# Causal mask moved from a TensorE matmul to a VectorE add, main-loop TensorE order changed, and the combine product rebuilt from split float32r parts

A Trainium2 kernel in raw Bass, reviewed for correctness before it was run.

## The reference

~~~python
import numpy as np
import jax
import jax.numpy as jnp
def _softmax(x, axis=-1):
    return jax.nn.softmax(x, axis=axis)
def _gelu(x):
    return jax.nn.gelu(x, approximate=True)
def _silu(x):
    return jax.nn.silu(x)
def _sigmoid(x):
    return jax.nn.sigmoid(x)
def _layernorm(x, axis=-1, eps=1e-05):
    m = jnp.mean(x, axis=axis, keepdims=True)
    v = jnp.var(x, axis=axis, keepdims=True)
    return (x - m) / jnp.sqrt(v + eps)
def _scatter_add(tgt, idx, src, axis=0):
    return tgt.at[idx].add(src)
def _segment_sum(src, seg, n):
    return jax.ops.segment_sum(src, seg, n)
kernel_name = 'mk_prb_d1_jaxref_r8_0a79ff'
def setup_inputs(seed: int=0):
    np.random.seed(seed)
    _w = jnp.asarray
    def _L0_attn_setup():
        import jax, jax.numpy as jnp
        import numpy as np
        D_MODEL = 128
        N_HEADS = 16
        D_HEAD = 64
        LAMBDA_INIT = 0.8
        key = jax.random.key(seed)
        ks = jax.random.split(key, 6)
        B, S = (2, 256)
        std = 0.02
        x = jax.random.normal(ks[0], (B, S, D_MODEL), dtype=jnp.float32)
        Wq = jax.random.normal(ks[1], (D_MODEL, 2 * N_HEADS * D_HEAD), dtype=jnp.float32) * std
        Wk = jax.random.normal(ks[2], (D_MODEL, 2 * N_HEADS * D_HEAD), dtype=jnp.float32) * std
        Wv = jax.random.normal(ks[3], (D_MODEL, 2 * N_HEADS * D_HEAD), dtype=jnp.float32) * std
        Wo = jax.random.normal(ks[4], (N_HEADS * D_HEAD, D_MODEL), dtype=jnp.float32) * std
        lq1 = jnp.zeros((D_HEAD,), dtype=jnp.float32)
        lk1 = jnp.zeros((D_HEAD,), dtype=jnp.float32)
        lq2 = jnp.zeros((D_HEAD,), dtype=jnp.float32)
        lk2 = jnp.zeros((D_HEAD,), dtype=jnp.float32)
        return {'x': x, 'Wq': Wq, 'Wk': Wk, 'Wv': Wv, 'Wo': Wo, 'lq1': lq1, 'lk1': lk1, 'lq2': lq2, 'lk2': lk2}
    _L0_attn_in = _L0_attn_setup()
    def _L0_ffn_setup():
        import jax, jax.numpy as jnp
        import numpy as np
        T, Z, D_DIM = (8, 256, 128)
        N_EXP, P_SLOT, H = (64, 32, 128)
        LN_EPS = 1e-05
        key = jax.random.key(seed)
        k = jax.random.split(key, 5)
        s = 0.02
        return {'x': jax.random.normal(k[0], (T, Z, D_DIM), dtype=jnp.float32), 'phi_w': jax.random.normal(k[1], (N_EXP * P_SLOT, D_DIM), dtype=jnp.float32) * s, 'phi_b': jax.random.normal(k[2], (N_EXP * P_SLOT,), dtype=jnp.float32) * s, 'expert_w': jax.random.normal(k[3], (N_EXP, D_DIM, H), dtype=jnp.float32) * s, 'expert_b': jax.random.normal(k[4], (N_EXP, H), dtype=jnp.float32) * s}
    _L0_ffn_in = _L0_ffn_setup()
    _d = {'L0_attn_x': _L0_attn_in['x'], 'L0_attn_Wq': _L0_attn_in['Wq'], 'L0_attn_Wk': _L0_attn_in['Wk'], 'L0_attn_Wv': _L0_attn_in['Wv'], 'L0_attn_Wo': _L0_attn_in['Wo'], 'L0_attn_lq1': _L0_attn_in['lq1'], 'L0_attn_lk1': _L0_attn_in['lk1'], 'L0_attn_lq2': _L0_attn_in['lq2'], 'L0_attn_lk2': _L0_attn_in['lk2'], 'L0_ffn_phi_w': _L0_ffn_in['phi_w'], 'L0_ffn_phi_b': _L0_ffn_in['phi_b'], 'L0_ffn_expert_w': _L0_ffn_in['expert_w'], 'L0_ffn_expert_b': _L0_ffn_in['expert_b']}
    _x0 = _d['L0_attn_x']
    _d['L0_attn_x'] = jax.random.normal(jax.random.fold_in(jax.random.key(seed), 1), (16, 256, 128), dtype=_x0.dtype)
    del _x0
    return _d
def reference(L0_attn_x, L0_attn_Wq, L0_attn_Wk, L0_attn_Wv, L0_attn_Wo, L0_attn_lq1, L0_attn_lk1, L0_attn_lq2, L0_attn_lk2, L0_ffn_phi_w, L0_ffn_phi_b, L0_ffn_expert_w, L0_ffn_expert_b):
    def _L0_attn_ref(x, Wq, Wk, Wv, Wo, lq1, lk1, lq2, lk2):
        import jax, jax.numpy as jnp
        import numpy as np
        D_MODEL = 128
        N_HEADS = 16
        D_HEAD = 64
        LAMBDA_INIT = 0.8
        B, S, D = x.shape
        h, dh = (N_HEADS, D_HEAD)
        q = (x @ Wq).reshape(B, S, 2, h, dh)
        k = (x @ Wk).reshape(B, S, 2, h, dh)
        v = (x @ Wv).reshape(B, S, 2, h, dh)
        q1, q2 = (q[:, :, 0], q[:, :, 1])
        k1, k2 = (k[:, :, 0], k[:, :, 1])
        v1, v2 = (v[:, :, 0], v[:, :, 1])
        scale = 1.0 / jnp.sqrt(jnp.asarray(dh, dtype=x.dtype))
        lam = jnp.exp(jnp.dot(lq1, lk1)) - jnp.exp(jnp.dot(lq2, lk2)) + LAMBDA_INIT
        causal = jnp.tril(jnp.ones((S, S), dtype=bool))
        neg_inf = jnp.asarray(-1e+30, dtype=x.dtype)
        s1 = jnp.einsum('bshd,bthd->bhst', q1, k1) * scale
        s2 = jnp.einsum('bshd,bthd->bhst', q2, k2) * scale
        s1 = jnp.where(causal, s1, neg_inf)
        s2 = jnp.where(causal, s2, neg_inf)
        a1 = jax.nn.softmax(s1, axis=-1)
        a2 = jax.nn.softmax(s2, axis=-1)
        o = jnp.einsum('bhst,bthd->bshd', a1, v1) - lam * jnp.einsum('bhst,bthd->bshd', a2, v2)
        o = o.reshape(B, S, h * dh) * (1.0 - LAMBDA_INIT)
        return o @ Wo
    def _L0_ffn_ref(x, phi_w, phi_b, expert_w, expert_b):
        import jax, jax.numpy as jnp
        import numpy as np
        T, Z, D_DIM = (8, 256, 128)
        N_EXP, P_SLOT, H = (64, 32, 128)
        LN_EPS = 1e-05
        t, z, d = x.shape
        n = expert_w.shape[0]
        p = phi_w.shape[0] // n
        logits = (jnp.einsum('tzd,ed->tze', x, phi_w) + phi_b).reshape(t, z, n, p)
        D = jax.nn.softmax(logits, axis=3)
        C = jax.nn.softmax(logits, axis=2)
        X_tilde = jnp.einsum('tznp,tzd->npd', D, x)
        X_tilde = jnp.clip(X_tilde, -33000.0, 65000.0)
        mu = jnp.mean(X_tilde, axis=-1, keepdims=True)
        var = jnp.mean(jnp.square(X_tilde - mu), axis=-1, keepdims=True)
        X_tilde = (X_tilde - mu) * jax.lax.rsqrt(var + LN_EPS)
        X_tilde = jnp.tanh(X_tilde)
        Y_tilde = jnp.einsum('npd,ndH->npH', X_tilde, expert_w) + expert_b[:, None, :]
        Y = jnp.einsum('tznp,npH->tzH', C, Y_tilde)
        return Y
    x = L0_attn_x
    xn = _layernorm(x, axis=-1)
    x = x + _L0_attn_ref(xn, L0_attn_Wq, L0_attn_Wk, L0_attn_Wv, L0_attn_Wo, L0_attn_lq1, L0_attn_lk1, L0_attn_lq2, L0_attn_lk2) + _L0_ffn_ref(xn, L0_ffn_phi_w, L0_ffn_phi_b, L0_ffn_expert_w, L0_ffn_expert_b)
    return x
_drawn_inputs = setup_inputs
def setup_inputs(seed=0):
    import zlib
    import numpy as np
    out = dict(_drawn_inputs(seed))
    spreads = {'L0_attn_lq1': (0.0, 2.0),
     'L0_attn_lk1': (0.0, 2.0),
     'L0_attn_lq2': (0.0, 0.8),
     'L0_attn_lk2': (0.0, 0.8)}
    factors = {'L0_attn_Wq': 8.0,
     'L0_attn_Wk': 8.0,
     'L0_attn_Wv': 8.0,
     'L0_attn_Wo': 8.0,
     'L0_ffn_phi_b': 64.0,
     'L0_ffn_phi_w': 8.0,
     'L0_ffn_expert_w': 8.0,
     'L0_ffn_expert_b': 55.394}
    for name, (base, spread) in spreads.items():
        noise = np.random.default_rng([zlib.crc32(name.encode()), seed]).standard_normal(out[name].shape)
        drawn = base * np.exp(spread * noise) if base else spread * noise
        out[name] = jnp.asarray(drawn.astype(out[name].dtype))
    for name, factor in factors.items():
        out[name] = (out[name] * factor).astype(out[name].dtype)
    return out
~~~

## The kernel before

This version passed the check below.

Parts that the change does not touch are left out, as marked.

~~~python
from contextlib import ExitStack
import numpy as np
import concourse.bass as bass
from concourse import mybir
from concourse.alu_op_type import AluOpType as ALU
F32 = mybir.dt.float32
F32R = mybir.dt.float32r
BF16 = mybir.dt.bfloat16
ACT = mybir.ActivationFunctionType
AX = mybir.AxisListType
P = 128
NB, S, D = 16, 256, 128
NT = NB * S
NTT = NT // P
DH = 64
NH = 16
NHH = 2 * NH
G = 4
NG = NHH // G
NPAIR = NB // 2
PT = 2 * S
NU = NG * NPAIR
NV = 2 * NU
NE, NP_, NS_ = 64, 32, 2048
NST = NS_ // P
BK = 512
LAMBDA_INIT = 0.8
OUT_SCALE = 1.0 - LAMBDA_INIT
SCORE_SCALE = DH ** -0.5
EPS = 1e-5
MASKED = -1e30
ITER = NTT
# ... lines 33 to 38 left out
def f32(ap):
    return ap.bitcast(F32)
def product3(pe, out, w_hi, w_lo, m_hi, m_lo, start=True, stop=True):
    pe.matmul(out, w_hi, m_hi, start=start, stop=False, skip_group_check=True)
    pe.matmul(out, w_hi, m_lo, start=False, stop=False, skip_group_check=True)
    return pe.matmul(out, w_lo, m_hi, start=False, stop=stop, skip_group_check=True)
def setup_phase(nc, env):
    NBANK = 6
    with ExitStack() as ctx:
        def sb(name, shape, dt=F32):
            return ctx.enter_context(nc.sbuf_tensor(name, shape, dt))
        def sem(name):
            return ctx.enter_context(nc.semaphore(name))
# ... lines 52 to 70 left out
        ps = ctx.enter_context(nc.psum_tensor("ps_setup", [P, NBANK, BK], F32))
        ps_b = ctx.enter_context(nc.psum_tensor("ps_phib", [P, BK], F32))
# ... lines 73 to 80 left out
        lam_step = sem("lam_step")
        lam_exp = sem("lam_exp")
        ab_stored = [sem(f"ab_stored{i}") for i in range(4)]
        xn_stored = sem("xn_stored")
        phib_done = sem("phib_done")
        phib_out = sem("phib_out")
        ident, identb, mask = env["ident"], env["identb"], env["mask"]
        xT, phiT = env["xT"], env["phiT"]
        ab_dram, xn_dram = env["ab_dram"], env["xn_dram"]
        jobs = [("phi", i) for i in range(4)] + [("x", i) for i in range(8)]
        jobs += [("wq", i) for i in range(4)] + [("wk", i) for i in range(4)] + [("A", i) for i in range(NG)]
        jobs += [("wv", i) for i in range(4)] + [("B", i) for i in range(NG)]
        SPLIT = ("phi", "x", "A", "B")
# ... lines 94 to 106 left out
        def _(sp):
# ... lines 108 to 119 left out
                             f32(stage[:, n % 4])).then_inc(ab_stored[n % 4], 16)
            for q in range(4):
                sp.wait_ge(ab_stored[q], 16 * len(ab_jobs) // 4)
            sp.wait_ge(xn_stored, 16)
        @block.gpsimd
        def _(pool):
            for t in (ident, identb):
                nc.gpsimd.memset(t[:], 0.0).then_inc(s_const, 1)
            nc.gpsimd.memset(mask[:], 0.0).then_inc(s_const, 1)
            pool.wait_ge(s_const, 3)
            for t in (ident, identb):
                nc.gpsimd.affine_select(out=t[:], in_=t[:], compare_op=ALU.not_equal, fill=1.0, base=0,
                                        pattern=[[-1, P]], channel_multiplier=1).then_inc(s_const, 1)
            nc.gpsimd.affine_select(out=mask[:], in_=mask[:], compare_op=ALU.is_ge, fill=MASKED, base=0,
                                    pattern=[[0, G], [-1, P]], channel_multiplier=1).then_inc(s_const, 1)
            nc.gpsimd.memset(env["o_acc"][:], 0.0)
            nc.gpsimd.memset(env["xt_acc"][:], 0.0)
            nsel = env["nsel_f"]
            nc.gpsimd.memset(nsel[:], 0.0).then_inc(s_const, 1)
            pool.wait_ge(s_const, 7)
            for n, base in enumerate((0, -NP_)):
                nc.gpsimd.affine_select(out=nsel[:], in_=nsel[:], compare_op=ALU.not_equal, fill=-1.0, base=base,
                                        pattern=[[0, P // NP_], [-1, NP_]], channel_multiplier=1).then_inc(s_const, 1)
                pool.wait_ge(s_const, 8 + n)
        @block.scalar
        def _(act):
            act.dma_start(wq[:], env["wq"]).then_inc(loaded["wq"], 16)
            act.dma_start(wk[:], env["wk"]).then_inc(loaded["wk"], 16)
            act.dma_start(phib_rows[:], env["phi_b"].rearrange("(t p) -> t p", p=P)).then_inc(loaded["phib"], 16)
            act.wait_ge(ln_step, 1)
            nc.scalar.activation(root[:], var[:], ACT.Sqrt).then_inc(var_root, 1)
            act.wait_ge(lam_step, 2)
            nc.scalar.activation(lexp[:], ldot[:], ACT.Exp).then_inc(lam_exp, 1)
            act.wait_ge(phib_done, 1)
            nc.scalar.activation(env["phibT"][:], ps_b[:, 0:NST], ACT.Copy).then_inc(phib_out, 1)
            for n, (kind, i) in enumerate(jobs):
                bank = ps[:, n % NBANK, :]
                act.wait_ge(job_done, n + 1)
                if kind in SPLIT:
# ... lines 159 to 161 left out
                    if kind == "A":
                        nc.scalar.activation(hi, bank, ACT.Copy, scale=SCORE_SCALE).then_inc(hi_out, 1)
                    elif kind == "B" and i < NG // 2:
                        nc.scalar.activation(hi, bank, ACT.Copy, scale=OUT_SCALE).then_inc(hi_out, 1)
                    elif kind == "B":
                        act.wait_ge(lam_step, 4)
                        nc.scalar.activation(hi, bank, ACT.Identity, scale=neg_lam[:]).then_inc(hi_out, 1)
                    else:
                        nc.scalar.activation(hi, bank, ACT.Copy).then_inc(hi_out, 1)
                else:
                    nc.scalar.activation(wT[kind][:, i * BK:(i + 1) * BK], bank, ACT.Copy).then_inc(hi_out, 1)
        @block.vector
        def _(dve):
# ... lines 175 to 180 left out
            dve.drain()
            nc.vector.tensor_scalar(var[:], mv[:, :, 1], EPS, None, ALU.add).then_inc(ln_step, 1)
            dve.wait_ge(var_root, 1)
            nc.vector.reciprocal(quot[:], root[:]).then_inc(ln_step, 1)
            dve.wait_ge(ln_step, 2)
            nc.vector.tensor_tensor(quot[:], quot[:], var[:], ALU.mult).then_inc(ln_step, 1)
            dve.wait_ge(ln_step, 3)
            nc.vector.tensor_tensor(quot[:], quot[:], root[:], ALU.add).then_inc(ln_step, 1)
            dve.wait_ge(ln_step, 4)
            nc.vector.tensor_scalar(quot[:], quot[:], 0.5, None, ALU.mult).then_inc(ln_step, 1)
# ... lines 191 to 199 left out
            dve.wait_ge(lam_step, 1)
            nc.vector.tensor_reduce(ldot[:], lprod[:], AX.X, ALU.add).then_inc(lam_step, 1)
            dve.wait_ge(lam_exp, 1)
            nc.vector.tensor_tensor(lam[:], lexp[:, 0:1], lexp[:, 1:2], ALU.subtract).then_inc(lam_step, 1)
            dve.wait_ge(lam_step, 3)
            nc.vector.tensor_scalar(neg_lam[:], lam[:], LAMBDA_INIT, -OUT_SCALE, ALU.add, ALU.mult).then_inc(lam_step, 1)
            dve.wait_ge(lam_step, 4)
            dve.wait_ge(s_const, 9)
            nc.vector.tensor_copy(env["nsel"][:], env["nsel_f"][:])
            for n, (kind, i) in enumerate(jobs):
                if kind not in SPLIT:
                    continue
                hi, lo = parts(kind, i)
                scale = {"A": SCORE_SCALE, "B": OUT_SCALE if i < NG // 2 else neg_lam[:]}.get(kind, 1.0)
                dve.wait_ge(hi_out, n + 1)
                nc.vector.scalar_tensor_tensor(out=lo, in0=ps[:, n % NBANK, :], scalar=scale, in1=f32(hi),
                                               op0=ALU.mult, op1=ALU.subtract).then_inc(lo_out, 1)
        @block.tensor
        def _(pe):
            pe.wait_ge(s_const, 6)
            pe.wait_ge(loaded["phib"], 16)
            pe.transpose(ps_b[:, 0:NST], phib_rows[:], ident[0:NST, 0:NST]).then_inc(phib_done, 1)
            need = {"phi": "phi", "wq": "wq", "wk": "wk", "wv": "wv", "B": "wo"}
            for n, (kind, i) in enumerate(jobs):
                if n >= NBANK:
                    pe.wait_ge(hi_out, n - NBANK + 1)
# ... lines 226 to 230 left out
                if kind in "AB" and i == 0:
                    pe.wait_ge(hi_out, at[("wk" if kind == "A" else "wv", 3)] + 1)
                for j in range(4):
                    out = ps[:, n % NBANK, j * P:(j + 1) * P]
# ... lines 235 to 253 left out
def main_phase(nc, env):
    with ExitStack() as ctx:
        def sb(name, shape, dt=F32):
            return ctx.enter_context(nc.sbuf_tensor(name, shape, dt))
        def psum(name, banks):
            return ctx.enter_context(nc.psum_tensor(name, [P, banks, BK], F32))
        def sem(name):
            return ctx.enter_context(nc.semaphore(name))
# ... lines 262 to 280 left out
        spare = sb("spare", [P, 1])
        ps_tu, ps_s, ps_t, ps_o = psum("ps_tu", 2), psum("ps_s", 3), psum("ps_t", 2), psum("ps_o", 1)
        xs_in = [sem("xs_in0"), sem("xs_in1")]
        a_in, b_in, fx_in, fxn_in, bias_in = (sem(n) for n in ("a_in", "b_in", "fx_in", "fxn_in", "bias_in"))
        tp_mm, u_mm, lg_mm, xt_mm, s_mm, t_mm, av_mm = (
            sem(n) for n in ("tp_mm", "u_mm", "lg_mm", "xt_mm", "s_mm", "t_mm", "av_mm"))
        tp_hi, tp_lo, u_out, lg_out, xt_out, t_out, o_out = (
            sem(n) for n in ("tp_hi", "tp_lo", "u_out", "lg_out", "xt_out", "t_out", "o_out"))
        max_done, exp_done, inv_done, norm_done = (sem(n) for n in ("max_done", "exp_done", "inv_done", "norm_done"))
        g_done, d_sub, d_exp, d_sum, d_inv, d_norm = (
            sem(n) for n in ("g_done", "d_sub", "d_exp", "d_sum", "d_inv", "d_norm"))
        m_done, c_sub, c_exp, c_sum = (sem(n) for n in ("m_done", "c_sub", "c_exp", "c_sum"))
        ident, identb, mask = env["ident"], env["identb"], env["mask"]
        xT, phiT, o_acc, xt_acc = env["xT"], env["phiT"], env["o_acc"], env["xt_acc"]
        m_all, c_all = env["m_all"], env["c_all"]
        ab_dram, xn_dram = env["ab_dram"], env["xn_dram"]
        block = ctx.enter_context(nc.Block())
        def run(eng, step):
            for it in range(3):
# ... lines 300 to 308 left out
        def _(sp):
            def load_xs(unit, q, pair):
                if not live(unit, NU):
                    return
                wait(sp, s_mm, 3 * (2 * (unit - 2) + 2))
                wait(sp, u_mm, 4 * (unit - 1))
                for h in range(2):
                    sp.dma_start(f32(xs[q][h][:]), f32(xT[h][:, bass.ds(pair * PT, PT)])).then_inc(xs_in[q], 16)
            def load_group(g, w, kind, count, s_in):
                wait(sp, count, G * NPAIR * g)
                for h in range(2):
                    sp.dma_start(f32(w[h][:]), ab_dram[kind, g, h]).then_inc(s_in, 16)
# ... lines 321 to 342 left out
            load_tile(0)
            sp.dma_start(bias[:], env["phi_b"].partition_broadcast(P)).then_inc(bias_in, 16)
            for it in range(per):
                iteration(it, it % per, 1 if it == per - 1 else None)
# ... lines 347 to 352 left out
        def _(pe):
            def transposes(v, q, ks):
                if ks[0] == 0:
                    pe.wait_ge(norm_done, v + 1)
                for k in ks:
                    n = 3 * v + k
# ... lines 359 to 369 left out
            def scores(v, j, unit, ks):
# ... lines 371 to 374 left out
                c0 = b * S
                for k in ks:
                    wait(pe, exp_done, 3 * (v - 1) + k + 1)
                    bank = ps_s[:, k, :]
                    if k == 0:
                        w, m = slice(c0, c0 + P), (slice(0, G), slice(c0, c0 + P))
                        masked, heads = bank.rearrange("p (h t) -> p h t", h=G), G
                        out = masked
                    else:
                        w, m = slice(c0 + P, c0 + S), (slice(2 * k - 2, 2 * k), slice(c0, c0 + S))
                        out = bank.rearrange("p (h t) -> p h t", h=2)
                        masked, heads = out[:, :, P:S], 2
                    product3(pe, out, xs[q][0][:, w], xs[q][1][:, w], tp[0][:, m[0], m[1]], tp[1][:, m[0], m[1]],
                             stop=False)
                    pe.matmul(masked, identb[:], mask[:, 0:heads, :], start=False, stop=True,
                              skip_group_check=True).then_inc(s_mm, 1)
            def logits(t, j):
                pe.wait_ge(fx_in, 32 * (t + 1))
                product3(pe, ps_tu[:, 0, :], fx[0][:], fx[1][:], phiT[0][:, j * BK:(j + 1) * BK],
                         phiT[1][:, j * BK:(j + 1) * BK]).then_inc(lg_mm, 1)
            def dispatch(t, j):
                if j == 0:
# ... lines 397 to 400 left out
                pe.matmul(ps_tu[:, 1, :], fxn[:], disp[:, bass.ds((t % 2) * NS_ + j * BK, BK)],
                          start=True, stop=True).then_inc(xt_mm, 1)
            def output(v, j, unit, part):
                b, q = j % 2, (j // 2) % 2
                if part == 0 and b == 0:
# ... lines 406 to 422 left out
            def make_tp(unit, q, g, jobs=range(G)):
                for i in jobs:
# ... lines 425 to 428 left out
                    product3(pe, ps_tu[:, i % 2, :], a_w[0][:, i * P:(i + 1) * P], a_w[1][:, i * P:(i + 1) * P],
                             xs[q][0][:], xs[q][1][:]).then_inc(tp_mm, 1)
            def make_u(unit, q, g, jobs=range(4)):
                for i in jobs:
# ... lines 433 to 437 left out
            state = {}
            def ring_free(i, unit, tp):
                if i == 0:
                    wait(pe, lg_out, state["lg"])
# ... lines 442 to 448 left out
            def step(it, j):
# ... lines 450 to 464 left out
                    logits(it, j)
                if live(it - 2, NTT):
                    dispatch(it - 2, j)
                state["lg"] = 4 * it + j + 1 if live(it, NTT) else 4 * NTT
                state["xt"] = 4 * (it - 2) + j + 1 if live(it - 2, NTT) else 0
                for part in range(2):
                    if live(v - 2, NV):
                        output(v - 2, (j + 2) % 4, unit - 1, part)
                    two = (2 * part, 2 * part + 1)
                    if j % 2 == 1 and live(unit + 1, NU):
                        make_tp(unit + 1, (j // 2 + 1) % 2, (2 * it + j // 2 + 1) // NPAIR, two)
                    if j % 2 == 0 and live(unit, NU):
                        make_u(unit, (j // 2) % 2, (2 * it + j // 2) // NPAIR, two)
            state["lg"] = state["xt"] = 0
            make_tp(0, 0, 0)
            run(pe, step)
        @block.scalar
        def _(act):
            def transposed_out(v, q):
                if live(v, NV):
                    for k in range(3):
                        act.wait_ge(t_mm, 3 * v + k + 1)
                        wait(act, av_mm, v)
                        nc.scalar.activation(pT[:, k, :], ps_t[:, (q + k) % 2, :], ACT.Copy).then_inc(t_out, 1)
            def softmax_exp(v, j):
                q = j % 2
                wait(act, t_mm, 3 * (v - 1))
                for k in range(3):
                    act.wait_ge(max_done, 3 * v + k + 1)
                    if k == 0:
                        wait(act, inv_done, v - 1)
                    for i in range(G if k == 0 else 2):
                        h = i if k == 0 else 2 * (k - 1) + i
# ... lines 498 to 500 left out
                        ins = nc.scalar.activation(dst, ps_s[:, k, i * width:(i + 1) * width], ACT.Exp,
                                                   bias=neg_max[:, q, c:c + 1], accum_out=total[:, q, c:c + 1])
                    ins.then_inc(exp_done, 1)
            def step(it, j):
                v = 4 * it + j
# ... lines 506 to 511 left out
                for part in range(2):
                    half = bass.ds(((it - 1) % 2) * NS_ + part * NS_ // 2, NS_ // 2)
                    if j == 1 and live(it - 1, NTT):
                        act.wait_ge(d_sub, it)
                        nc.scalar.activation(disp[:, half], disp[:, half], ACT.Exp).then_inc(d_exp, 1)
                    if j == 2 and live(it - 1, NTT):
                        act.wait_ge(c_sub, it)
                        nc.scalar.activation(logit[:, half], logit[:, half], ACT.Exp).then_inc(c_exp, 1)
                    two = (2 * part, 2 * part + 1)
                    if j % 2 == 1 and live(unit + 1, NU):
# ... lines 522 to 527 left out
            def take_tp(unit, jobs=range(G)):
                wait(act, s_mm, 6 * unit)
                for i in jobs:
                    act.wait_ge(tp_mm, G * unit + i + 1)
                    nc.scalar.activation(tp[0][:, i, :], ps_tu[:, i % 2, :], ACT.Copy).then_inc(tp_hi, 1)
            take_tp(0)
            run(act, step)
        @block.vector
        def _(dve):
            def bank_max(v, j):
                q = j % 2
                for k in range(3):
                    dve.wait_ge(s_mm, 3 * v + k + 1)
                    if k == 0:
                        wait(dve, exp_done, 3 * (v - 1))
                    heads = G if k == 0 else 2
                    c = 0 if k == 0 else G + 2 * (k - 1)
                    nc.vector.tensor_reduce(neg_max[:, q, c:c + heads],
                                            ps_s[:, k, :].rearrange("p (h t) -> p h t", h=heads),
                                            AX.X, ALU.max, negate=True).then_inc(max_done, 1)
            def take_tp_lo(unit):
                for i in range(G):
                    dve.wait_ge(tp_hi, G * unit + i + 1)
                    nc.vector.tensor_tensor(tp[1][:, i, :], ps_tu[:, i % 2, :], f32(tp[0][:, i, :]),
                                            ALU.subtract).then_inc(tp_lo, 1)
            def step(it, j):
                v = 4 * it + j
                unit = 2 * it + j // 2
                t = it - 1
                if j % 2 == 0 and live(unit - 2, NU):
                    dve.wait_ge(av_mm, 2 * (unit - 1))
                    wait(dve, o_out, unit - 2)
                    o = o_acc[:, bass.ds(((unit - 2) % NPAIR) * PT, PT)]
                    nc.vector.tensor_tensor(o, ps_o[:, 0, :], o, ALU.add).then_inc(o_out, 1)
                if live(v, NV):
                    bank_max(v, j)
                if live(it, NTT):
# ... lines 565 to 569 left out
                    nc.vector.tensor_tensor(logit[:, bass.ds((it % 2) * NS_ + j * BK, BK)], ps_tu[:, 0, :],
                                            bias[:, j * BK:(j + 1) * BK], ALU.add).then_inc(lg_out, 1)
                if live(it - 2, NTT):
                    dve.wait_ge(xt_mm, 4 * (it - 2) + j + 1)
                    wait(dve, xt_out, 4 * (it - 3) + j + 1)
                    acc = xt_acc[:, j * BK:(j + 1) * BK]
                    nc.vector.tensor_tensor(acc, ps_tu[:, 1, :], acc, ALU.add).then_inc(xt_out, 1)
                if live(v, NV):
                    dve.wait_ge(exp_done, 3 * v + 3)
                    wait(dve, norm_done, v - 1)
                    nc.vector.reciprocal(inv[:, j % 2, :], total[:, j % 2, :]).then_inc(inv_done, 1)
                if j % 2 == 1 and live(unit + 1, NU):
                    take_tp_lo(unit + 1)
                if live(t, NTT):
# ... lines 584 to 587 left out
                    if j == 0:
# ... lines 589 to 593 left out
                        nc.vector.tensor_tensor(dt_e, lt_e, gmax[:].unsqueeze(2).to_broadcast([P, NE, NP_]),
                                                ALU.subtract).then_inc(d_sub, 1)
                    if j == 1:
                        nc.vector.tensor_reduce(m_all[:, bass.ds(t * NP_, NP_)],
                                                lt.rearrange("p (e s) -> p s e", s=NP_), AX.X,
                                                ALU.max).then_inc(m_done, 1)
                    if j == 2:
                        dve.wait_ge(d_exp, 2 * (t + 1))
                        nc.vector.memset(spare[:], 0.0)
                        nc.vector.tensor_reduce(dsum[:], dt_e, AX.X, ALU.add).then_inc(d_sum, 1)
                        dve.wait_ge(d_sum, t + 1)
                        wait(dve, d_norm, t)
                        nc.vector.reciprocal(dinv[:], dsum[:]).then_inc(d_inv, 1)
                    if j == 3:
                        dve.wait_ge(c_exp, 2 * (t + 1))
                        nc.vector.tensor_reduce(c_all[:, bass.ds(t * NP_, NP_)],
                                                lt.rearrange("p (e s) -> p s e", s=NP_), AX.X,
                                                ALU.add).then_inc(c_sum, 1)
            take_tp_lo(0)
            run(dve, step)
        @block.gpsimd
        def _(pool):
            def step(it, j):
                v = 4 * it + j
                t = it - 1
                if j == 2 and live(t, NTT):
                    pool.wait_ge(m_done, t + 1)
                    lt = logit[:, bass.ds((t % 2) * NS_, NS_)].rearrange("p (e s) -> p e s", s=NP_)
                    nc.gpsimd.tensor_tensor(lt, lt, m_all[:, bass.ds(t * NP_, NP_)].unsqueeze(1)
                                            .to_broadcast([P, NE, NP_]), ALU.subtract).then_inc(c_sub, 1)
                if j == 3 and live(t, NTT):
                    pool.wait_ge(d_inv, t + 1)
                    dt = disp[:, bass.ds((t % 2) * NS_, NS_)].rearrange("p (e s) -> p e s", s=NP_)
                    nc.gpsimd.tensor_tensor(dt, dt, dinv[:].unsqueeze(2).to_broadcast([P, NE, NP_]),
                                            ALU.mult).then_inc(d_norm, 1)
                if live(v, NV):
                    q = j % 2
                    pool.wait_ge(inv_done, v + 1)
                    nc.gpsimd.tensor_tensor(e0[q][:], e0[q][:], inv[:, q, 0:G].unsqueeze(2)
                                            .to_broadcast([P, G, P]), ALU.mult)
                    nc.gpsimd.tensor_tensor(e1[q][:], e1[q][:], inv[:, q, G:2 * G].unsqueeze(2)
                                            .to_broadcast([P, G, S]), ALU.mult).then_inc(norm_done, 1)
            run(pool, step)
def experts_phase(nc, env):
    with ExitStack() as ctx:
        def sb(name, shape, dt=F32):
            return ctx.enter_context(nc.sbuf_tensor(name, shape, dt))
        def sem(name):
            return ctx.enter_context(nc.semaphore(name))
# ... lines 643 to 651 left out
        ps = ctx.enter_context(nc.psum_tensor("ps_e", [P, 8, BK], F32))
# ... lines 653 to 660 left out
        NQ = NST // 4
        NL = NTT // 4
        block = ctx.enter_context(nc.Block())
        @block.sync
        def _(sp):
            sp.dma_start(ew[:], env["expert_w"].rearrange("n d h -> d n h")).then_inc(ew_in, 16)
            per_tile = env["expert_b"].rearrange("(t r) h -> r t h", r=4)
            for r in range(4):
                sp.dma_start(eb[NP_ * r:NP_ * (r + 1)], per_tile[r].partition_broadcast(NP_)).then_inc(eb_in, 16)
            sp.wait_ge(ew_in, 16)
            sp.wait_ge(eb_in, 64)
        @block.scalar
        def _(act):
            nc.scalar.activation(ln_c[:], c_all[:], ACT.Ln).then_inc(lnc_done, 1)
            for c in range(NQ):
                act.wait_ge(xs_mm, c + 1)
                nc.scalar.activation(xslot[:, 4 * c:4 * c + 4, :], ps[:, c, :], ACT.Copy).then_inc(xs_out, 1)
            act.wait_ge(ln2, 1)
            nc.scalar.activation(root[:], var[:], ACT.Sqrt).then_inc(root_done, 1)
            for c in range(NL):
                act.wait_ge(lt_mm, c + 1)
                nc.scalar.activation(lseT[:, c * BK:(c + 1) * BK], ps[0:2 * NP_, 4 + c % 4, :],
                                     ACT.Copy).then_inc(lt_out, 1)
            for c in range(NQ):
                act.wait_ge(xhat, c + 1)
                part = xslot[:, 4 * c:4 * c + 4, :]
                nc.scalar.activation(part, part, ACT.Tanh).then_inc(th, 1)
            for c in range(NQ):
                act.wait_ge(xh_mm, c + 1)
                nc.scalar.activation(xhT[:, c * BK:(c + 1) * BK], ps[:, c, :], ACT.Copy).then_inc(xh_out, 1)
        @block.vector
        def _(dve):
            nc.vector.tensor_scalar(xt_acc[:], xt_acc[:], -33000.0, 65000.0, ALU.max, ALU.min).then_inc(clip_done, 1)
            dve.wait_ge(lnc_done, 1)
            nc.vector.tensor_tensor(ln_c[:], ln_c[:], m_all[:], ALU.add).then_inc(lse_done, 1)
            dve.wait_ge(lse_done, 1)
            by_tile = ln_c[:].rearrange("p (t s) -> p t s", s=NP_)
            nc.vector.tensor_copy(lse_parts[:, :, 0, :], by_tile).then_inc(lse_split, 1)
            dve.wait_ge(lse_split, 1)
            nc.vector.tensor_tensor(lse_parts[:, :, 1, :], by_tile, f32(lse_parts[:, :, 0, :]),
                                    ALU.subtract).then_inc(lse_split, 1)
            for t in range(NST):
                if t % 4 == 0:
# ... lines 704 to 708 left out
            dve.drain()
            nc.vector.tensor_scalar(var[:], mv[:, :, 1], EPS, None, ALU.add).then_inc(ln2, 1)
            dve.wait_ge(root_done, 1)
            nc.vector.reciprocal(quot[:], root[:]).then_inc(ln2, 1)
            dve.wait_ge(ln2, 2)
            nc.vector.tensor_tensor(quot[:], quot[:], var[:], ALU.mult).then_inc(ln2, 1)
            dve.wait_ge(ln2, 3)
            nc.vector.tensor_tensor(quot[:], quot[:], root[:], ALU.add).then_inc(ln2, 1)
            dve.wait_ge(ln2, 4)
            nc.vector.tensor_scalar(quot[:], quot[:], 0.5, None, ALU.mult).then_inc(ln2, 1)
# ... lines 719 to 721 left out
            for t in range(NST):
                ins = nc.vector.tensor_scalar(xslot[:, t, :], xslot[:, t, :], mv[:, t, 0:1], rstd[:, t:t + 1],
                                              ALU.subtract, ALU.mult)
                if t % 4 == 3:
                    ins.then_inc(xhat, 1)
            dve.wait_ge(eb_in, 64)
            for c in range(NQ):
                dve.wait_ge(y_mm, c + 1)
                nc.vector.tensor_tensor(y_t[:, 4 * c:4 * c + 4, :], ps[:, 4 + c, :].rearrange("p (t h) -> p t h", t=4),
                                        eb[:, 4 * c:4 * c + 4, :], ALU.add).then_inc(y_out, 1)
        @block.tensor
        def _(pe):
            pe.wait_ge(clip_done, 1)
            for t in range(NST):
                mm = pe.transpose(ps[:, t // 4, (t % 4) * P:(t % 4 + 1) * P], xt_acc[:, t * P:(t + 1) * P], ident[:])
                if t % 4 == 3:
                    mm.then_inc(xs_mm, 1)
            pe.wait_ge(lse_split, 2)
            for t in range(NTT):
# ... lines 741 to 744 left out
                if t % 4 == 3:
                    mm.then_inc(lt_mm, 1)
            for t in range(NST):
                if t % 4 == 0:
# ... lines 749 to 754 left out
            for t in range(NST):
# ... lines 756 to 761 left out
                if t % 4 == 3:
                    mm.then_inc(y_mm, 1)
def combine_phase(nc, env):
    with ExitStack() as ctx:
        def sb(name, shape, dt=F32):
            return ctx.enter_context(nc.sbuf_tensor(name, shape, dt))
        def psum(name, banks):
            return ctx.enter_context(nc.psum_tensor(name, [P, banks, BK], F32))
        def sem(name):
            return ctx.enter_context(nc.semaphore(name))
        R = 4
        LAG = 2
        cT = sb("cT", [P, R, BK])
        fin = sb("fin", [P, PT])
        xres = sb("xres", [P, 2, 4, D])
        res = sb("res", [P, 2, 4, D])
        ps_l, ps_y, ps_f = psum("ps_l", R), psum("ps_y", 1), psum("ps_f", 1)
        lt_mm, c_exp, y_mm, fin_done, f_mm, res_done = (
            sem(n) for n in ("lt2_mm", "c2_exp", "y2_mm", "fin_done", "f_mm", "res_done"))
        x_in = [sem("x_in0"), sem("x_in1")]
        stored = [sem("stored0"), sem("stored1")]
        ident, xT, phiT, nsel, lseT = env["ident"], env["xT"], env["phiT"], env["nsel"], env["lseT"]
        y_t, phibT, o_acc = env["y_t"], env["phibT"], env["o_acc"]
        x_pair = env["x"].rearrange("(n t p) d -> n p t d", p=P, t=4)
        out_pair = env["out"].rearrange("(n t p) d -> n p t d", p=P, t=4)
        block = ctx.enter_context(nc.Block())
        @block.sync
        def _(sp):
            for p in range(NPAIR):
                wait(sp, res_done, p - 1)
                sp.dma_start(xres[:, p % 2], x_pair[p]).then_inc(x_in[p % 2], 16)
        @block.gpsimd
        def _(pool):
            for p in range(NPAIR):
                pool.wait_ge(res_done, p + 1)
                pool.dma_start(out_pair[p], res[:, p % 2]).then_inc(stored[p % 2], 16)
            for q in range(2):
                pool.wait_ge(stored[q], 16 * NPAIR // 2)
        @block.tensor
        def _(pe):
            def untranspose(p):
                pe.wait_ge(fin_done, p + 1)
                wait(pe, res_done, p)
                for i in range(4):
                    mm = pe.transpose(ps_f[:, 0, i * P:(i + 1) * P], fin[:, i * P:(i + 1) * P], ident[:])
                mm.then_inc(f_mm, 1)
            def pair(p):
                tok = bass.ds(p * PT, PT)
                for st in range(NST + LAG):
                    if st < NST:
                        wait(pe, c_exp, NST * p + st - R + 1)
                        w = slice(st * P, (st + 1) * P)
                        product3(pe, ps_l[:, st % R, :], phiT[0][:, w], phiT[1][:, w], xT[0][:, tok], xT[1][:, tok],
                                 stop=False)
                        pe.matmul(ps_l[:, st % R, :], nsel[:], lseT[:, tok], start=False, stop=True,
                                  skip_group_check=True).then_inc(lt_mm, 1)
                    if st >= LAG:
                        c = st - LAG
                        pe.wait_ge(c_exp, NST * p + c + 1)
                        if c == 0:
                            wait(pe, fin_done, p)
                        pe.matmul(ps_y[:, 0, :], y_t[:, c, :], cT[:, c % R, :], start=(c == 0), stop=(c == NST - 1),
                                  skip_group_check=True).then_inc(y_mm, 1)
                    if st == 5 and live(p - 1, NPAIR):
                        untranspose(p - 1)
            pair(0)
            with pe.Fori(1, NPAIR) as p:
                pair(p)
            untranspose(NPAIR - 1)
        @block.scalar
        def _(act):
            def pair(p):
                for st in range(NST):
                    act.wait_ge(lt_mm, NST * p + st + 1)
                    wait(act, y_mm, NST * p + st - R + 1)
                    nc.scalar.activation(cT[:, st % R, :], ps_l[:, st % R, :], ACT.Exp,
                                         bias=phibT[:, st:st + 1]).then_inc(c_exp, 1)
            pair(0)
            with act.Fori(1, NPAIR) as p:
                pair(p)
        @block.vector
        def _(dve):
            def add_x(p):
                dve.wait_ge(f_mm, p + 1)
                dve.wait_ge(x_in[p % 2], 16 * (p // 2 + 1))
                wait(dve, stored[p % 2], 16 * (p // 2))
                nc.vector.tensor_tensor(res[:, p % 2], ps_f[:, 0, :].rearrange("p (t d) -> p t d", t=4),
                                        xres[:, p % 2], ALU.add).then_inc(res_done, 1)
            for p in range(NPAIR):
                dve.wait_ge(y_mm, NST * (p + 1))
                wait(dve, f_mm, p)
                nc.vector.tensor_tensor(fin[:], ps_y[:, 0, :], o_acc[:, p * PT:(p + 1) * PT],
                                        ALU.add).then_inc(fin_done, 1)
                add_x(p)
def build(nc, x, wq, wk, wv, wo, lq1, lk1, lq2, lk2, phi_w, phi_b, expert_w, expert_b, out):
    with ExitStack() as ctx:
        def sb(name, shape, dt=F32):
            return ctx.enter_context(nc.sbuf_tensor(name, shape, dt))
        env = dict(x=x.rearrange("b s d -> (b s) d"), wq=wq, wk=wk, wv=wv, wo=wo, lq1=lq1, lk1=lk1, lq2=lq2, lk2=lk2,
                   phi_w=phi_w, phi_b=phi_b, expert_w=expert_w, expert_b=expert_b,
                   out=out.rearrange("b s d -> (b s) d"))
        env["ab_dram"] = nc.dram_tensor("ab_scratch", [2, NG, 2, P, G * P], F32, kind="Internal").ap()
        env["xn_dram"] = nc.dram_tensor("xn_scratch", [NTT, P, D], F32, kind="Internal").ap()
        env["ident"] = sb("ident", [P, P])
        env["identb"] = sb("identb", [P, P], BF16)
        env["mask"] = sb("mask", [P, G, P], BF16)
        env["xT"] = [sb(f"xT{h}", [P, NT], F32R) for h in range(2)]
        env["phiT"] = [sb(f"phiT{h}", [P, NS_], F32R) for h in range(2)]
        env["phibT"] = sb("phibT", [P, NST])
        env["nsel_f"] = sb("nsel_f", [2 * NP_, P])
        env["nsel"] = sb("nsel", [2 * NP_, P], F32R)
        env["o_acc"] = sb("o_acc", [P, NT])
        env["xt_acc"] = sb("xt_acc", [P, NS_])
        env["m_all"] = sb("m_all", [P, NTT * NP_])
        env["c_all"] = sb("c_all", [P, NTT * NP_])
        setup_phase(nc, env)
        main_phase(nc, env)
        env["y_t"] = sb("y_t", [P, NST, D])
        env["lseT"] = sb("lseT", [2 * NP_, NT], F32R)
        experts_phase(nc, env)
        combine_phase(nc, env)
_INS = ["L0_attn_x", "L0_attn_Wq", "L0_attn_Wk", "L0_attn_Wv", "L0_attn_Wo", "L0_attn_lq1", "L0_attn_lk1",
        "L0_attn_lq2", "L0_attn_lk2", "L0_ffn_phi_w", "L0_ffn_phi_b", "L0_ffn_expert_w", "L0_ffn_expert_b"]
def kernel(**inputs):
# ... lines 886 to 889 left out
    for name in _INS:
        a = np.ascontiguousarray(inputs[name])
        arrays[f"in_{name}"] = a
        args.append(nc.dram_tensor(f"in_{name}", a.shape, mybir.dt.from_np(a.dtype), kind="ExternalInput").ap())
    out = nc.dram_tensor("out_dram", (NB, S, D), F32, kind="ExternalOutput").ap()
# ... lines 895 to 898 left out
~~~

## The change

The version takes work off TensorE. The causal mask is now added in place to the score banks by VectorE, so the bf16 identity and its masking matmul go away. The final product of expert outputs and combine weights becomes three float32r matmuls on high and low parts, replacing one float32 matmul. ScalarE writes the rounded exponential and VectorE forms its remainder, scheduled around the finish of the previous pair. In the main loop the projection matmuls are issued ahead of the attention output, so that their evacuations start sooner.

~~~diff
--- before.py
+++ after.py
@@ -83,9 +83,9 @@
         ab_stored = [sem(f"ab_stored{i}") for i in range(4)]
         xn_stored = sem("xn_stored")
         phib_done = sem("phib_done")
         phib_out = sem("phib_out")
-        ident, identb, mask = env["ident"], env["identb"], env["mask"]
+        ident, mask = env["ident"], env["mask"]
         xT, phiT = env["xT"], env["phiT"]
         ab_dram, xn_dram = env["ab_dram"], env["xn_dram"]
         jobs = [("phi", i) for i in range(4)] + [("x", i) for i in range(8)]
         jobs += [("wq", i) for i in range(4)] + [("wk", i) for i in range(4)] + [("A", i) for i in range(NG)]
@@ -122,26 +122,24 @@
                 sp.wait_ge(ab_stored[q], 16 * len(ab_jobs) // 4)
             sp.wait_ge(xn_stored, 16)
         @block.gpsimd
         def _(pool):
-            for t in (ident, identb):
+            for t in (ident, mask):
                 nc.gpsimd.memset(t[:], 0.0).then_inc(s_const, 1)
-            nc.gpsimd.memset(mask[:], 0.0).then_inc(s_const, 1)
-            pool.wait_ge(s_const, 3)
-            for t in (ident, identb):
-                nc.gpsimd.affine_select(out=t[:], in_=t[:], compare_op=ALU.not_equal, fill=1.0, base=0,
-                                        pattern=[[-1, P]], channel_multiplier=1).then_inc(s_const, 1)
+            pool.wait_ge(s_const, 2)
+            nc.gpsimd.affine_select(out=ident[:], in_=ident[:], compare_op=ALU.not_equal, fill=1.0, base=0,
+                                    pattern=[[-1, P]], channel_multiplier=1).then_inc(s_const, 1)
             nc.gpsimd.affine_select(out=mask[:], in_=mask[:], compare_op=ALU.is_ge, fill=MASKED, base=0,
                                     pattern=[[0, G], [-1, P]], channel_multiplier=1).then_inc(s_const, 1)
             nc.gpsimd.memset(env["o_acc"][:], 0.0)
             nc.gpsimd.memset(env["xt_acc"][:], 0.0)
             nsel = env["nsel_f"]
             nc.gpsimd.memset(nsel[:], 0.0).then_inc(s_const, 1)
-            pool.wait_ge(s_const, 7)
+            pool.wait_ge(s_const, 5)
             for n, base in enumerate((0, -NP_)):
                 nc.gpsimd.affine_select(out=nsel[:], in_=nsel[:], compare_op=ALU.not_equal, fill=-1.0, base=base,
                                         pattern=[[0, P // NP_], [-1, NP_]], channel_multiplier=1).then_inc(s_const, 1)
-                pool.wait_ge(s_const, 8 + n)
+                pool.wait_ge(s_const, 6 + n)
         @block.scalar
         def _(act):
             act.dma_start(wq[:], env["wq"]).then_inc(loaded["wq"], 16)
             act.dma_start(wk[:], env["wk"]).then_inc(loaded["wk"], 16)
@@ -203,9 +201,9 @@
             nc.vector.tensor_tensor(lam[:], lexp[:, 0:1], lexp[:, 1:2], ALU.subtract).then_inc(lam_step, 1)
             dve.wait_ge(lam_step, 3)
             nc.vector.tensor_scalar(neg_lam[:], lam[:], LAMBDA_INIT, -OUT_SCALE, ALU.add, ALU.mult).then_inc(lam_step, 1)
             dve.wait_ge(lam_step, 4)
-            dve.wait_ge(s_const, 9)
+            dve.wait_ge(s_const, 7)
             nc.vector.tensor_copy(env["nsel"][:], env["nsel_f"][:])
             for n, (kind, i) in enumerate(jobs):
                 if kind not in SPLIT:
                     continue
@@ -215,9 +213,9 @@
                 nc.vector.scalar_tensor_tensor(out=lo, in0=ps[:, n % NBANK, :], scalar=scale, in1=f32(hi),
                                                op0=ALU.mult, op1=ALU.subtract).then_inc(lo_out, 1)
         @block.tensor
         def _(pe):
-            pe.wait_ge(s_const, 6)
+            pe.wait_ge(s_const, 3)
             pe.wait_ge(loaded["phib"], 16)
             pe.transpose(ps_b[:, 0:NST], phib_rows[:], ident[0:NST, 0:NST]).then_inc(phib_done, 1)
             need = {"phi": "phi", "wq": "wq", "wk": "wk", "wv": "wv", "B": "wo"}
             for n, (kind, i) in enumerate(jobs):
@@ -285,13 +283,14 @@
         tp_mm, u_mm, lg_mm, xt_mm, s_mm, t_mm, av_mm = (
             sem(n) for n in ("tp_mm", "u_mm", "lg_mm", "xt_mm", "s_mm", "t_mm", "av_mm"))
         tp_hi, tp_lo, u_out, lg_out, xt_out, t_out, o_out = (
             sem(n) for n in ("tp_hi", "tp_lo", "u_out", "lg_out", "xt_out", "t_out", "o_out"))
-        max_done, exp_done, inv_done, norm_done = (sem(n) for n in ("max_done", "exp_done", "inv_done", "norm_done"))
+        mask_done, max_done, exp_done, inv_done, norm_done = (
+            sem(n) for n in ("mask_done", "max_done", "exp_done", "inv_done", "norm_done"))
         g_done, d_sub, d_exp, d_sum, d_inv, d_norm = (
             sem(n) for n in ("g_done", "d_sub", "d_exp", "d_sum", "d_inv", "d_norm"))
         m_done, c_sub, c_exp, c_sum = (sem(n) for n in ("m_done", "c_sub", "c_exp", "c_sum"))
-        ident, identb, mask = env["ident"], env["identb"], env["mask"]
+        ident, mask = env["ident"], env["mask"]
         xT, phiT, o_acc, xt_acc = env["xT"], env["phiT"], env["o_acc"], env["xt_acc"]
         m_all, c_all = env["m_all"], env["c_all"]
         ab_dram, xn_dram = env["ab_dram"], env["xn_dram"]
         block = ctx.enter_context(nc.Block())
@@ -377,18 +376,13 @@
                     wait(pe, exp_done, 3 * (v - 1) + k + 1)
                     bank = ps_s[:, k, :]
                     if k == 0:
                         w, m = slice(c0, c0 + P), (slice(0, G), slice(c0, c0 + P))
-                        masked, heads = bank.rearrange("p (h t) -> p h t", h=G), G
-                        out = masked
                     else:
                         w, m = slice(c0 + P, c0 + S), (slice(2 * k - 2, 2 * k), slice(c0, c0 + S))
-                        out = bank.rearrange("p (h t) -> p h t", h=2)
-                        masked, heads = out[:, :, P:S], 2
-                    product3(pe, out, xs[q][0][:, w], xs[q][1][:, w], tp[0][:, m[0], m[1]], tp[1][:, m[0], m[1]],
-                             stop=False)
-                    pe.matmul(masked, identb[:], mask[:, 0:heads, :], start=False, stop=True,
-                              skip_group_check=True).then_inc(s_mm, 1)
+                    out = bank.rearrange("p (h t) -> p h t", h=G if k == 0 else 2)
+                    product3(pe, out, xs[q][0][:, w], xs[q][1][:, w], tp[0][:, m[0], m[1]],
+                             tp[1][:, m[0], m[1]]).then_inc(s_mm, 1)
             def logits(t, j):
                 pe.wait_ge(fx_in, 32 * (t + 1))
                 product3(pe, ps_tu[:, 0, :], fx[0][:], fx[1][:], phiT[0][:, j * BK:(j + 1) * BK],
                          phiT[1][:, j * BK:(j + 1) * BK]).then_inc(lg_mm, 1)
@@ -467,15 +461,15 @@
                     dispatch(it - 2, j)
                 state["lg"] = 4 * it + j + 1 if live(it, NTT) else 4 * NTT
                 state["xt"] = 4 * (it - 2) + j + 1 if live(it - 2, NTT) else 0
                 for part in range(2):
-                    if live(v - 2, NV):
-                        output(v - 2, (j + 2) % 4, unit - 1, part)
                     two = (2 * part, 2 * part + 1)
                     if j % 2 == 1 and live(unit + 1, NU):
                         make_tp(unit + 1, (j // 2 + 1) % 2, (2 * it + j // 2 + 1) // NPAIR, two)
                     if j % 2 == 0 and live(unit, NU):
                         make_u(unit, (j // 2) % 2, (2 * it + j // 2) // NPAIR, two)
+                    if live(v - 2, NV):
+                        output(v - 2, (j + 2) % 4, unit - 1, part)
             state["lg"] = state["xt"] = 0
             make_tp(0, 0, 0)
             run(pe, step)
         @block.scalar
@@ -541,8 +535,13 @@
                     if k == 0:
                         wait(dve, exp_done, 3 * (v - 1))
                     heads = G if k == 0 else 2
                     c = 0 if k == 0 else G + 2 * (k - 1)
+                    diagonal = ps_s[:, k, :].rearrange("p (h t) -> p h t", h=heads)
+                    if k > 0:
+                        diagonal = diagonal[:, :, P:S]
+                    nc.vector.tensor_tensor(diagonal, diagonal, mask[:, 0:heads, :], ALU.add).then_inc(mask_done, 1)
+                    dve.wait_ge(mask_done, 3 * v + k + 1)
                     nc.vector.tensor_reduce(neg_max[:, q, c:c + heads],
                                             ps_s[:, k, :].rearrange("p (h t) -> p h t", h=heads),
                                             AX.X, ALU.max, negate=True).then_inc(max_done, 1)
             def take_tp_lo(unit):
@@ -726,10 +725,16 @@
                     ins.then_inc(xhat, 1)
             dve.wait_ge(eb_in, 64)
             for c in range(NQ):
                 dve.wait_ge(y_mm, c + 1)
-                nc.vector.tensor_tensor(y_t[:, 4 * c:4 * c + 4, :], ps[:, 4 + c, :].rearrange("p (t h) -> p t h", t=4),
-                                        eb[:, 4 * c:4 * c + 4, :], ALU.add).then_inc(y_out, 1)
+                part = slice(4 * c, 4 * c + 4)
+                nc.vector.tensor_tensor(eb[:, part, :], ps[:, 4 + c, :].rearrange("p (t h) -> p t h", t=4),
+                                        eb[:, part, :], ALU.add).then_inc(y_out, 1)
+                dve.wait_ge(y_out, 3 * c + 1)
+                nc.vector.tensor_copy(y_t[0][:, part, :], eb[:, part, :]).then_inc(y_out, 1)
+                dve.wait_ge(y_out, 3 * c + 2)
+                nc.vector.tensor_tensor(y_t[1][:, part, :], eb[:, part, :], f32(y_t[0][:, part, :]),
+                                        ALU.subtract).then_inc(y_out, 1)
         @block.tensor
         def _(pe):
             pe.wait_ge(clip_done, 1)
             for t in range(NST):
@@ -771,14 +776,15 @@
             return ctx.enter_context(nc.semaphore(name))
         R = 4
         LAG = 2
         cT = sb("cT", [P, R, BK])
+        c_hi, c_lo = (sb(n, [P, R, BK], F32R) for n in ("c_hi", "c_lo"))
         fin = sb("fin", [P, PT])
         xres = sb("xres", [P, 2, 4, D])
         res = sb("res", [P, 2, 4, D])
         ps_l, ps_y, ps_f = psum("ps_l", R), psum("ps_y", 1), psum("ps_f", 1)
-        lt_mm, c_exp, y_mm, fin_done, f_mm, res_done = (
-            sem(n) for n in ("lt2_mm", "c2_exp", "y2_mm", "fin_done", "f_mm", "res_done"))
+        lt_mm, c_exp, c_low, y_mm, fin_done, f_mm, res_done = (
+            sem(n) for n in ("lt2_mm", "c2_exp", "c2_low", "y2_mm", "fin_done", "f_mm", "res_done"))
         x_in = [sem("x_in0"), sem("x_in1")]
         stored = [sem("stored0"), sem("stored1")]
         ident, xT, phiT, nsel, lseT = env["ident"], env["xT"], env["phiT"], env["nsel"], env["lseT"]
         y_t, phibT, o_acc = env["y_t"], env["phibT"], env["o_acc"]
@@ -816,13 +822,13 @@
                         pe.matmul(ps_l[:, st % R, :], nsel[:], lseT[:, tok], start=False, stop=True,
                                   skip_group_check=True).then_inc(lt_mm, 1)
                     if st >= LAG:
                         c = st - LAG
-                        pe.wait_ge(c_exp, NST * p + c + 1)
+                        pe.wait_ge(c_low, NST * p + c + 1)
                         if c == 0:
                             wait(pe, fin_done, p)
-                        pe.matmul(ps_y[:, 0, :], y_t[:, c, :], cT[:, c % R, :], start=(c == 0), stop=(c == NST - 1),
-                                  skip_group_check=True).then_inc(y_mm, 1)
+                        product3(pe, ps_y[:, 0, :], y_t[0][:, c, :], y_t[1][:, c, :], c_hi[:, c % R, :],
+                                 c_lo[:, c % R, :], start=(c == 0), stop=(c == NST - 1)).then_inc(y_mm, 1)
                     if st == 5 and live(p - 1, NPAIR):
                         untranspose(p - 1)
             pair(0)
             with pe.Fori(1, NPAIR) as p:
@@ -833,8 +839,9 @@
             def pair(p):
                 for st in range(NST):
                     act.wait_ge(lt_mm, NST * p + st + 1)
                     wait(act, y_mm, NST * p + st - R + 1)
+                    nc.scalar.activation(c_hi[:, st % R, :], ps_l[:, st % R, :], ACT.Exp, bias=phibT[:, st:st + 1])
                     nc.scalar.activation(cT[:, st % R, :], ps_l[:, st % R, :], ACT.Exp,
                                          bias=phibT[:, st:st + 1]).then_inc(c_exp, 1)
             pair(0)
             with act.Fori(1, NPAIR) as p:
@@ -846,14 +853,31 @@
                 dve.wait_ge(x_in[p % 2], 16 * (p // 2 + 1))
                 wait(dve, stored[p % 2], 16 * (p // 2))
                 nc.vector.tensor_tensor(res[:, p % 2], ps_f[:, 0, :].rearrange("p (t d) -> p t d", t=4),
                                         xres[:, p % 2], ALU.add).then_inc(res_done, 1)
-            for p in range(NPAIR):
+            def low_parts(p, tiles):
+                for st in tiles:
+                    dve.wait_ge(c_exp, NST * p + st + 1)
+                    wait(dve, y_mm, NST * p + st - R + 1)
+                    nc.vector.tensor_tensor(c_lo[:, st % R, :], cT[:, st % R, :], f32(c_hi[:, st % R, :]),
+                                            ALU.subtract).then_inc(c_low, 1)
+            def finish(p):
                 dve.wait_ge(y_mm, NST * (p + 1))
                 wait(dve, f_mm, p)
                 nc.vector.tensor_tensor(fin[:], ps_y[:, 0, :], o_acc[:, p * PT:(p + 1) * PT],
                                         ALU.add).then_inc(fin_done, 1)
-                add_x(p)
+            EARLY = 2
+            for p in range(NPAIR + 1):
+                if p < NPAIR:
+                    low_parts(p, range(EARLY))
+                if p > 0:
+                    finish(p - 1)
+                if p < NPAIR:
+                    low_parts(p, range(EARLY, 8))
+                if p > 0:
+                    add_x(p - 1)
+                if p < NPAIR:
+                    low_parts(p, range(8, NST))
 def build(nc, x, wq, wk, wv, wo, lq1, lk1, lq2, lk2, phi_w, phi_b, expert_w, expert_b, out):
     with ExitStack() as ctx:
         def sb(name, shape, dt=F32):
             return ctx.enter_context(nc.sbuf_tensor(name, shape, dt))
@@ -862,9 +886,8 @@
                    out=out.rearrange("b s d -> (b s) d"))
         env["ab_dram"] = nc.dram_tensor("ab_scratch", [2, NG, 2, P, G * P], F32, kind="Internal").ap()
         env["xn_dram"] = nc.dram_tensor("xn_scratch", [NTT, P, D], F32, kind="Internal").ap()
         env["ident"] = sb("ident", [P, P])
-        env["identb"] = sb("identb", [P, P], BF16)
         env["mask"] = sb("mask", [P, G, P], BF16)
         env["xT"] = [sb(f"xT{h}", [P, NT], F32R) for h in range(2)]
         env["phiT"] = [sb(f"phiT{h}", [P, NS_], F32R) for h in range(2)]
         env["phibT"] = sb("phibT", [P, NST])
@@ -875,9 +898,9 @@
         env["m_all"] = sb("m_all", [P, NTT * NP_])
         env["c_all"] = sb("c_all", [P, NTT * NP_])
         setup_phase(nc, env)
         main_phase(nc, env)
-        env["y_t"] = sb("y_t", [P, NST, D])
+        env["y_t"] = [sb(f"y_t{h}", [P, NST, D], F32R) for h in range(2)]
         env["lseT"] = sb("lseT", [2 * NP_, NT], F32R)
         experts_phase(nc, env)
         combine_phase(nc, env)
 _INS = ["L0_attn_x", "L0_attn_Wq", "L0_attn_Wk", "L0_attn_Wv", "L0_attn_Wo", "L0_attn_lq1", "L0_attn_lk1",
~~~

## The check

The check is the build for the chip, then a run in the instruction-level simulator with its race detector on. The run must end, and the outputs must be finite and agree with the reference within bounds. The ways it can end:

A. it passes
B. a data race: two accesses to the same memory (SBUF, PSUM or DRAM) that nothing orders, a PSUM bank conflict among them
C. a semaphore race: a wait that different increments can meet, or an increment or clear that is not ordered with a wait and can change what the wait sees
D. deadlock or hang: instructions wait on each other for ever, whether the build finds the cycle, the simulator stops, or the run times out
E. NaN or inf turns up in an output or on the way
F. wrong values: finite, but they differ from the reference by more than the check allows
G. a read of memory that was never written or still holds another tile's data, or an access out of bounds
H. the build refuses the kernel: no space, an operand or instruction that the hardware rules do not allow, or a check of the builder such as low-precision accumulation
I. the chip stops the program with an error

## The review, before the run

**TensorE order in the main loop (least trusted, because helper bodies are left out).** `output(v - 2, ...)` now follows `make_tp` or `make_u` within each part. The danger is a cycle: projections 2 and 3 need ScalarE to evacuate 0 and 1, while ScalarE waits in `transposed_out` on `wait(act, av_mm, v)`.

That cycle closes only if step v copies the transposes of v-1. The two-bank `ps_t` ring (`(q + k) % 2`) should make transpose k=2 wait for copy k=0, and that copy needs `av_mm`. All transposes stand before the outputs in a step. A lag of one would therefore already have hung the old version, so the lag is two.

Step v then needs `av_mm >= v-2`, met by TensorE step v-1. `make_*` 0 and 1 need `lg_out` and `xt_out`, and neither depends on this step's output. `take_tp_lo` needs `tp_hi` 2 and 3, hence output part 0. That needs `t_out`, older `u_out` and `o_out`, all produced earlier. No cycle found.

**U buffer.** `make_u(unit)` runs while unit-1 is still to be read, so two copies must exist. The last reader of unit-2 is in TensorE step 2·unit-1, before either order.

**Score banks.** TensorE writes bank k, and `s_mm` now rides on the last of the three products, which covers the bank with `stop=True`. VectorE waits `s_mm 3*v+k+1`, adds the mask, waits `mask_done 3*v+k+1`, reduces, and increments `max_done`. ScalarE reads after `max_done`, and TensorE rewrites after `exp_done`. One `mask_done` increment per bank gives 3 per v and 384 in all, matching the waits.

Shapes are [128,4,128] for k=0 and [128,2,128] at `P:S` otherwise. There is one PSUM input, an fp32 output in PSUM and a bf16 mask in SBUF, which the Trainium skill's PSUM page allows. Adding 0 is exact, and adding -1e30 leaves exp at 0. The mask comes from the setup block, as `o_acc` does.

**`s_const`.** Two memsets, two selects, one memset and two selects make 2, 4, 5, 7. The Pool waits are 2, 5, 6, 7 and VectorE waits 7. TensorE waits 3, which is the `ident` select in Pool order. TensorE no longer reads the mask. The old wait for 6 also had later increments behind it.

**Experts.** `y_out` goes 3c+1, 3c+2, 3c+3, with self-waits on the first two. `eb` is updated in place after `eb_in` 64. Copy to F32R, then subtract the `f32` view, is the idiom already used for `lse_parts`. `y_t` grows by 8 KiB per partition; a rough total near 182 KiB fits.

**Combine buffers.** ScalarE rewrites `c_hi` and `cT` after `y_mm` for tile st-4. That product waited on `c_low` for the same tile, so VectorE's reads are covered transitively. `c_lo` has its own `y_mm` wait. `c_exp` sits on the second activation and in-order ScalarE covers the first, as in `softmax_exp`. It also protects `ps_l`, now read twice.

**Combine progress.** In pair p TensorE issues logits 0, 1, 2 and then product 0, which needs `c_low` 16p+1 and `fin_done` p. VectorE does lows 0 and 1, then `finish(p-1)`. Its `y_mm` 16p was reached before pair p began, and its `f_mm` p-1 came from step 5 of pair p-1.

Lows 2 to 7 follow. Low 7 needs product 3, issued at st=5. `add_x(p-1)` then needs `f_mm` p, produced at st=5 after `fin_done` p and `res_done` p-1, both already met. The extra trip p=8 runs `finish(7)` and `add_x(7)`, paired with the trailing `untranspose(7)`. Totals are 128 for `c_exp`, `c_low` and `y_mm`.

**Accumulation and numerics.** `start` is true only on the first product of c=0, and `stop` only on the last of c=15. Both exponentials use the same input and bias, so `cT - c_hi` is the true remainder. The dropped low-by-low term is negligible.

**Remaining doubt.** A leftover use of `identb`, or a wait on an old count, in code not shown.

Chances: A 89%, B 3%, C 1%, D 3%, E 0.5%, F 1.5%, G 0.5%, H 1%, I 0.5%.

Forecast: A

## The result

The version passed the check.

## Why

The run shows that the version builds, ends, and agrees with the reference. The orderings below are read from the code. The slips are counterfactuals and were not run.

**Combine, VectorE schedule.** This is the tightest visible place, because VectorE now feeds TensorE through `c_low`. In pair p ≥ 1, TensorE issues logits 0, 1 and 2. It then stands at product 0 (st=2), which needs `c_low` 16p+1 and, by `wait(pe, fin_done, p)`, `finish(p-1)`.

`EARLY = 2` places lows 0 and 1 before `finish(p-1)`. Of TensorE's work in pair p they need only logits 0 and 1. By the same count three early lows would also go through (not run). With four, VectorE would stand at low 3, ahead of `finish(p-1)` in its code. TensorE would stand at product 0, ahead of logits 3. Low 3 needs logits 3 through `c_exp`, and product 0 needs `finish(p-1)`, so the kernel would deadlock (not run).

The place of `add_x(p-1)` matters too. It waits for `f_mm` p, from `untranspose(p-1)` at st=5. That stands after product 3 in TensorE's code, and product 3 needs low 3. The old order, `add_x` straight after `finish`, would now put `add_x` ahead of low 3 and deadlock (not run). The kernel places `low_parts(p, range(EARLY, 8))` between the two. Low 7 needs `y_mm` 16p+4, which product 3 supplies.

**Combine, buffers.** ScalarE rewrites a slot after `wait(act, y_mm, NST * p + st - R + 1)`. That product had waited for the `c_low` of the same tile, so VectorE's reads of `c_hi` and `cT` are over. `c_lo` is guarded by its own `y_mm` wait. With TensorE left waiting on `c_exp`, it would read `c_lo` unordered with VectorE's write (not run).

**Combine, accumulation.** `start=(c == 0), stop=(c == NST - 1)` is passed into `product3`. Its default `start=True` would restart the sum at every tile (not run). `y_mm` still rises once per tile, 128 in all. `cT - c_hi` is the rounding remainder, because both exponentials have the same input and bias.

**Mask.** The identity matmul had added `mask[p, t]` to row p. The VectorE add does the same with the mask in the same layout, on all of bank 0 and on `P:S` of the other two. `s_mm` still rises once per bank, so the other waits on it keep their counts. `dve.wait_ge(mask_done, 3 * v + k + 1)` orders the add before the reduce. `max_done` follows the reduce and releases ScalarE.

**Constants.** `s_const` now reaches 2, 4, 5 and 7, and the Pool waits are 2, 5, 6 and 7. VectorE's wait left at 9, or Pool's at 7 before the `nsel` selects, would never be met (not run).

**Experts.** Each trip raises `y_out` three times, and the self-waits are 3c+1 and 3c+2. The copy therefore follows the add, and the subtraction follows the copy.

**What is not settled.** The bodies of `output`, `make_tp`, `make_u`, `ring_free` and the first half of TensorE's `step` are partly left out. The pass shows that the new order of projections and output does not hang in the simulator. How much slack it has cannot be read here. No error figure, memory total or time is shown either.

## On a chip

Nothing shown ran on a chip. The Trainium skill's ScalarE page gives `exp` a measured error of up to 165 ULP for inputs in [1, 2); no error figure is shown for this kernel, so the chip's margin against the bounds stays open; so does whether float32r rounds there as it does in the simulator, on which nothing is shown. From the code, TensorE's `wait_ge(s_const, 3)` also relies on the Pool engine completing the `ident` select before the mask select.

## The review in hindsight

The forecast was right. The step that decided it is the walk through pair p of the combine phase. It put TensorE at product 0 needing `c_low` 16p+1 and `fin_done` p. It then showed that lows 0 and 1 come first in VectorE's code, and that `add_x(p-1)` comes after the lows that TensorE needs to reach st=5. That closed the one new cross-engine loop that can be read in full. The counts for `s_const`, `mask_done` and `y_out` settled those three semaphores.

One step is weaker than it sounds. "All transposes stand before the outputs in a step" is stated as fact. The printed end of TensorE's `step` holds no call of `transposes`, which makes it likely, but the start of `step` and most of the helper bodies are left out. The lag of two and "No cycle found" rest on it. The review did say that this area deserved the least trust, and the run bears out its conclusion, though not each link. "A rough total near 182 KiB" is given without its terms.

The review showed that `EARLY = 2` works but did not say how far it could move. By the same count three would work and four would not.

## What to carry to other kernels

When an engine gets new results to produce for another engine in a loop, recheck every wait in its code that used to be harmless. Place each wait in code order against the work that the other engine still needs. Here the old `finish` then `add_x` order had to be split for that reason.

When a matmul that carried the semaphore increment is removed, check that the last remaining matmul carries it and that the count per trip is unchanged. When setup instructions are removed, recount every wait on their semaphore on every engine.
